# Expert down-projection repacked to 128-partition contraction, with new weight layout, PSUM assignment and buffer sizes

A Trainium2 kernel in raw Bass, reviewed for correctness before it was run.

## The reference

~~~python
import numpy as np
import jax
import jax.numpy as jnp
def _softmax(x, axis=-1):
    return jax.nn.softmax(x, axis=axis)
def _gelu(x):
    return jax.nn.gelu(x, approximate=True)
def _silu(x):
    return jax.nn.silu(x)
def _sigmoid(x):
    return jax.nn.sigmoid(x)
def _layernorm(x, axis=-1, eps=1e-05):
    m = jnp.mean(x, axis=axis, keepdims=True)
    v = jnp.var(x, axis=axis, keepdims=True)
    return (x - m) / jnp.sqrt(v + eps)
def _scatter_add(tgt, idx, src, axis=0):
    return tgt.at[idx].add(src)
def _segment_sum(src, seg, n):
    return jax.ops.segment_sum(src, seg, n)
kernel_name = 'mk_seq_postln_d1_jaxref_r4_8657d5'
def setup_inputs(seed: int=0):
    np.random.seed(seed)
    _w = jnp.asarray
    def _L0_attn_setup():
        import jax, jax.numpy as jnp
        import numpy as np
        H = 16
        EPS_DEN = 1e-06
        def _decay_scan(x, decay, init):
            xT = jnp.moveaxis(x, 2, 0)
            def step(s, xt):
                s = decay * s + xt
                return (s, s)
            _, ys = jax.lax.scan(step, init, xT)
            return jnp.moveaxis(ys, 0, 2)
        def _phi(z):
            return jax.nn.elu(z) + 1.0
        def _reference_tuple_inner(x, w_qkv, w_out, decay_param):
            B, T, Hid = x.shape
            D = Hid // H
            qkv = x @ w_qkv
            q, k, v = jnp.split(qkv, 3, axis=-1)
            def to_bhtd(t):
                return t.reshape(B, T, H, D).transpose(0, 2, 1, 3)
            q = _phi(to_bhtd(q))
            k = _phi(to_bhtd(k))
            v = to_bhtd(v)
            decay = jax.nn.sigmoid(decay_param).reshape(1, H, 1)
            init = jnp.zeros((B, H, D), dtype=x.dtype)
            running_kv = _decay_scan(k * v, decay, init)
            running_ksum = _decay_scan(k, decay, init)
            den = jnp.clip(jnp.sum(q * running_ksum, axis=-1, keepdims=True), EPS_DEN, None)
            out = q * running_kv / den
            out = out.transpose(0, 2, 1, 3).reshape(B, T, Hid) @ w_out
            new_kv = running_kv[:, :, -1, :]
            new_ksum = running_ksum[:, :, -1, :]
            return (out, new_kv, new_ksum)
        key = jax.random.key(seed)
        k1, k2, k3 = jax.random.split(key, 3)
        x = jax.random.normal(k1, (2, 1024, 512), dtype=jnp.float32)
        w_qkv = jax.random.normal(k2, (512, 1536), dtype=jnp.float32) * 0.02
        w_out = jax.random.normal(k3, (512, 512), dtype=jnp.float32) * 0.02
        decay_param = jnp.full((H,), 0.95, dtype=jnp.float32)
        return {'x': x, 'w_qkv': w_qkv, 'w_out': w_out, 'decay_param': decay_param}
    _L0_attn_in = _L0_attn_setup()
    def _L0_ffn_setup():
        import jax, jax.numpy as jnp
        import numpy as np
        E = 64
        K = 6
        CAP = 128
        SCALE = 1.0
        H = 512
        I = 192
        SI = I * 2
        B, S = (2, 256)
        def _moe(x, gate_w, gate_up_proj, down_proj, shared_gate_w, shared_up_w, shared_down_w):
            b, s, h = x.shape
            T = b * s
            xf = x.reshape(T, h)
            scores = jax.nn.softmax(xf @ gate_w.T, axis=-1)
            topk_w, topk_idx = jax.lax.top_k(scores, K)
            topk_w = topk_w * SCALE
            flat_e = topk_idx.reshape(-1)
            order = jnp.argsort(flat_e)
            sorted_e = flat_e[order]
            sorted_tok = (order // K).astype(jnp.int32)
            sorted_w = topk_w.reshape(-1)[order]
            counts = jnp.zeros((E,), jnp.int32).at[flat_e].add(1)
            offsets = jnp.cumsum(counts) - counts
            pos = jnp.arange(T * K, dtype=jnp.int32) - offsets[sorted_e]
            buf_tok = jnp.full((E, CAP), T, jnp.int32).at[sorted_e, pos].set(sorted_tok, mode='drop')
            buf_w = jnp.zeros((E, CAP), x.dtype).at[sorted_e, pos].set(sorted_w, mode='drop')
            xp = jnp.concatenate([xf, jnp.zeros((1, h), x.dtype)], axis=0)
            gx = xp[buf_tok]
            gu = jnp.einsum('ech,ehi->eci', gx, gate_up_proj)
            g, u = jnp.split(gu, 2, axis=-1)
            hid = jax.nn.silu(g) * u
            eo = jnp.einsum('eci,eih->ech', hid, down_proj) * buf_w[..., None]
            routed = jnp.zeros((T + 1, h), x.dtype).at[buf_tok.reshape(-1)].add(eo.reshape(-1, h))[:T]
            shared = jax.nn.silu(xf @ shared_gate_w.T) * (xf @ shared_up_w.T) @ shared_down_w.T
            return (routed + shared).reshape(b, s, h)
        key = jax.random.key(seed)
        ks = jax.random.split(key, 7)
        x = jax.random.normal(ks[0], (B, S, H), jnp.float32)
        gate_w = jax.random.normal(ks[1], (E, H), jnp.float32) * 0.02
        gate_up_proj = jax.random.normal(ks[2], (E, H, 2 * I), jnp.float32) * 0.02
        down_proj = jax.random.normal(ks[3], (E, I, H), jnp.float32) * 0.02
        shared_gate_w = jax.random.normal(ks[4], (SI, H), jnp.float32) * 0.02
        shared_up_w = jax.random.normal(ks[5], (SI, H), jnp.float32) * 0.02
        shared_down_w = jax.random.normal(ks[6], (H, SI), jnp.float32) * 0.02
        return dict(x=x, gate_w=gate_w, gate_up_proj=gate_up_proj, down_proj=down_proj, shared_gate_w=shared_gate_w, shared_up_w=shared_up_w, shared_down_w=shared_down_w)
    _L0_ffn_in = _L0_ffn_setup()
    _d = {'L0_attn_x': _L0_attn_in['x'], 'L0_attn_w_qkv': _L0_attn_in['w_qkv'], 'L0_attn_w_out': _L0_attn_in['w_out'], 'L0_attn_decay_param': _L0_attn_in['decay_param'], 'L0_ffn_gate_w': _L0_ffn_in['gate_w'], 'L0_ffn_gate_up_proj': _L0_ffn_in['gate_up_proj'], 'L0_ffn_down_proj': _L0_ffn_in['down_proj'], 'L0_ffn_shared_gate_w': _L0_ffn_in['shared_gate_w'], 'L0_ffn_shared_up_w': _L0_ffn_in['shared_up_w'], 'L0_ffn_shared_down_w': _L0_ffn_in['shared_down_w']}
    _x0 = _d['L0_attn_x']
    _d['L0_attn_x'] = jax.random.normal(jax.random.fold_in(jax.random.key(seed), 1), (1, 4096, 512), dtype=_x0.dtype)
    del _x0
    return _d
def reference(L0_attn_x, L0_attn_w_qkv, L0_attn_w_out, L0_attn_decay_param, L0_ffn_gate_w, L0_ffn_gate_up_proj, L0_ffn_down_proj, L0_ffn_shared_gate_w, L0_ffn_shared_up_w, L0_ffn_shared_down_w):
    def _L0_attn_ref(x, w_qkv, w_out, decay_param):
        import jax, jax.numpy as jnp
        import numpy as np
        H = 16
        EPS_DEN = 1e-06
        def _decay_scan(x, decay, init):
            xT = jnp.moveaxis(x, 2, 0)
            def step(s, xt):
                s = decay * s + xt
                return (s, s)
            _, ys = jax.lax.scan(step, init, xT)
            return jnp.moveaxis(ys, 0, 2)
        def _phi(z):
            return jax.nn.elu(z) + 1.0
        def _reference_tuple_inner(x, w_qkv, w_out, decay_param):
            B, T, Hid = x.shape
            D = Hid // H
            qkv = x @ w_qkv
            q, k, v = jnp.split(qkv, 3, axis=-1)
            def to_bhtd(t):
                return t.reshape(B, T, H, D).transpose(0, 2, 1, 3)
            q = _phi(to_bhtd(q))
            k = _phi(to_bhtd(k))
            v = to_bhtd(v)
            decay = jax.nn.sigmoid(decay_param).reshape(1, H, 1)
            init = jnp.zeros((B, H, D), dtype=x.dtype)
            running_kv = _decay_scan(k * v, decay, init)
            running_ksum = _decay_scan(k, decay, init)
            den = jnp.clip(jnp.sum(q * running_ksum, axis=-1, keepdims=True), EPS_DEN, None)
            out = q * running_kv / den
            out = out.transpose(0, 2, 1, 3).reshape(B, T, Hid) @ w_out
            new_kv = running_kv[:, :, -1, :]
            new_ksum = running_ksum[:, :, -1, :]
            return (out, new_kv, new_ksum)
        return _reference_tuple_inner(x, w_qkv, w_out, decay_param)[0]
    def _L0_ffn_ref(x, gate_w, gate_up_proj, down_proj, shared_gate_w, shared_up_w, shared_down_w):
        import jax, jax.numpy as jnp
        import numpy as np
        E = 64
        K = 6
        CAP = 128
        SCALE = 1.0
        H = 512
        I = 192
        SI = I * 2
        B, S = (2, 256)
        def _moe(x, gate_w, gate_up_proj, down_proj, shared_gate_w, shared_up_w, shared_down_w):
            b, s, h = x.shape
            T = b * s
            xf = x.reshape(T, h)
            scores = jax.nn.softmax(xf @ gate_w.T, axis=-1)
            topk_w, topk_idx = jax.lax.top_k(scores, K)
            topk_w = topk_w * SCALE
            flat_e = topk_idx.reshape(-1)
            order = jnp.argsort(flat_e)
            sorted_e = flat_e[order]
            sorted_tok = (order // K).astype(jnp.int32)
            sorted_w = topk_w.reshape(-1)[order]
            counts = jnp.zeros((E,), jnp.int32).at[flat_e].add(1)
            offsets = jnp.cumsum(counts) - counts
            pos = jnp.arange(T * K, dtype=jnp.int32) - offsets[sorted_e]
            buf_tok = jnp.full((E, CAP), T, jnp.int32).at[sorted_e, pos].set(sorted_tok, mode='drop')
            buf_w = jnp.zeros((E, CAP), x.dtype).at[sorted_e, pos].set(sorted_w, mode='drop')
            xp = jnp.concatenate([xf, jnp.zeros((1, h), x.dtype)], axis=0)
            gx = xp[buf_tok]
            gu = jnp.einsum('ech,ehi->eci', gx, gate_up_proj)
            g, u = jnp.split(gu, 2, axis=-1)
            hid = jax.nn.silu(g) * u
            eo = jnp.einsum('eci,eih->ech', hid, down_proj) * buf_w[..., None]
            routed = jnp.zeros((T + 1, h), x.dtype).at[buf_tok.reshape(-1)].add(eo.reshape(-1, h))[:T]
            shared = jax.nn.silu(xf @ shared_gate_w.T) * (xf @ shared_up_w.T) @ shared_down_w.T
            return (routed + shared).reshape(b, s, h)
        return _moe(x, gate_w, gate_up_proj, down_proj, shared_gate_w, shared_up_w, shared_down_w)
    x = L0_attn_x
    x = _layernorm(x + _L0_attn_ref(x, L0_attn_w_qkv, L0_attn_w_out, L0_attn_decay_param), axis=-1)
    x = _layernorm(x + _L0_ffn_ref(x, L0_ffn_gate_w, L0_ffn_gate_up_proj, L0_ffn_down_proj, L0_ffn_shared_gate_w, L0_ffn_shared_up_w, L0_ffn_shared_down_w), axis=-1)
    return x
_drawn_inputs = setup_inputs
def setup_inputs(seed=0):
    import zlib
    import numpy as np
    out = dict(_drawn_inputs(seed))
    spreads = {'L0_attn_decay_param': (0.949999988079071, 0.6)}
    factors = {'L0_attn_w_qkv': 8.0,
     'L0_attn_w_out': 8.0,
     'L0_ffn_gate_w': 8.0,
     'L0_ffn_gate_up_proj': 8.0,
     'L0_ffn_down_proj': 8.0}
    for name, (base, spread) in spreads.items():
        noise = np.random.default_rng([zlib.crc32(name.encode()), seed]).standard_normal(out[name].shape)
        drawn = base * np.exp(spread * noise) if base else spread * noise
        out[name] = jnp.asarray(drawn.astype(out[name].dtype))
    for name, factor in factors.items():
        out[name] = (out[name] * factor).astype(out[name].dtype)
    return out
~~~

## The kernel before

This version passed the check below.

Parts that the change does not touch are left out, as marked.

~~~python
from contextlib import ExitStack
import numpy as np
import concourse.bass as bass
from concourse import mybir
F32 = mybir.dt.float32
F32R = mybir.dt.float32r
BF16 = mybir.dt.bfloat16
U32 = mybir.dt.uint32
ALU = mybir.AluOpType
ACT = mybir.ActivationFunctionType
AX = mybir.AxisListType
P = 128
HEADS = 16
TOP_K = 6
CAP = 128
HALF = 32
BIG = 1 << 19
LOWEST, HIGHEST = -3.0e38, 3.0e38
EPS_NORM = 1e-5
EPS_DEN = 1e-6
class Map:
    def __init__(self, nc, start, end):
        self.nc, self.at, self.end = nc, start, end
    def place(self, name, shape, dt=F32):
        size = int(np.prod(shape[1:])) * (2 if dt == BF16 else 4)
        offset = self.at
        self.at += (size + 31) // 32 * 32
        assert self.at <= self.end, (name, self.at, self.end)
        return self.nc.alloc_sbuf_tensor_at(name, shape, dt, offset=offset)
def three(a_hi, a_lo, b_hi, b_lo):
    return [(a_hi, b_hi), (a_hi, b_lo), (a_lo, b_hi)]
def build(nc, x, x_t, w_qkv, w_out, decay_param, gate_t, w_gu, w_down, sg_t, su_t, sd_t, out):
    T, D = x.shape
    E, _, _, GU = w_gu.shape
    I = GU // 2
    SI = sg_t.shape[1]
    BT = 512
    NB = T // BT
    NJ = BT // P
    NT = T // P
    KC = D // P
    SC = SI // P
    IH = I // 2
    SLOTS = E * CAP
    HW = D // HEADS
    TAIL = 4
    EARLY = NB - TAIL
    SET = 1
    NG, ND, NXG, AHEAD = 4, 3, 6, 4
    STEPS = NB * KC
    UNITS = 2 * SC + NJ // 2
    assert SC < NJ and KC == NJ and SI == GU and NB % 2 == 0
    x1_dram = nc.dram_tensor("x1_rows", (T, D + E), F32, kind="Internal").ap()
    x1t_dram = nc.dram_tensor("x1_turned", (NB, P, KC, BT), F32, kind="Internal").ap()
    acc_dram = [nc.dram_tensor(f"acc_rows{i}", (T, D), F32, kind="Internal").ap() for i in range(2)]
    table_dram = nc.dram_tensor("slot_table", (SLOTS, 1), U32, kind="Internal").ap()
    table_v = table_dram.rearrange("(s e) w -> s (e w)", e=E)
    wq_v = w_qkv.rearrange("(k p) n -> p k n", p=P)
    start, end = (nc.sbuf_base + 31) // 32 * 32, nc.sbuf_usable_end
    both = Map(nc, start, end)
    ident = both.place("ident", [P, P])
    minus_half = both.place("minus_half", [P, 1])
    table_sb = both.place("table_sb", [P, E], U32)
    stats = both.place("stats", [P, 6])
    mv = [both.place(f"mv{i}", [P, 2]) for i in range(4)]
    rstd = [both.place(f"rstd{i}", [P, 1]) for i in range(4)]
    shift = [both.place(f"shift{i}", [P, 1]) for i in range(4)]
    FRING = 8
    fin_sum, fin_mean, fin_square, fin_rstd, fin_shift = [both.place(f"fin_{s}", [P, FRING])
                                                          for s in ("sum", "mean", "square", "rstd", "shift")]
    wgu_at = [both.at + 4 * i * KC * GU for i in range(2)]
    wgu_buf = [both.place(f"wgu{i}", [P, KC, GU]) for i in range(2)]
    wdn_buf = [both.place(f"wdn{i}", [IH, 2, D]) for i in range(2)]
    att = Map(nc, both.at, end)
    wqkv_hi = att.place("wqkv_hi", [P, 3 * KC, KC, P], F32R)
    wqkv_lo = att.place("wqkv_lo", [P, 3 * KC, KC, P], F32R)
    x_stage = [att.place(f"x_stage{i}", [P, BT]) for i in range(2)]
    x_hi = [att.place(f"x_hi{i}", [P, KC, BT], F32R) for i in range(2)]
    x_lo = [att.place(f"x_lo{i}", [P, KC, BT], F32R) for i in range(2)]
    projected_end = att.at
    e_sb = [att.place(f"e{i}", [P, BT]) for i in range(2)]
    relu_sb = att.place("relu", [P, BT])
    phi_k = att.place("phi_k", [P, BT])
    kv = att.place("kv", [P, BT])
    run_k = att.place("run_k", [P, BT])
# ... lines 86 to 149 left out
    su_lo = over_lo.place("su_lo", [P, KC, SI], F32R)
    sg_lo = over_lo.place("sg_lo", [P, KC, SI], F32R)
    hid_lo = over_lo.place("hid_lo", [P, SC, BT], F32R)
    over_hi = Map(nc, hi_at, lo_at)
    x1t_lo = over_hi.place("x1t_lo", [P, KC, BT], F32R)
    sg_hi = over_hi.place("sg_hi", [P, KC, SI], F32R)
    hid_hi = over_hi.place("hid_hi", [P, SC, BT], F32R)
    silu_s = over_hi.place("silu_s", [P, BT])
    hid_s = over_hi.place("hid_s", [P, BT])
    tanh_s = Map(nc, xs_at, x_at).place("tanh_s", [P, BT])
    x1t_stage = Map(nc, x_at, x_at + half).place("x1t_stage", [P, KC, BT])
    x1t_hi = Map(nc, x_at + 2 * half, x_at + 3 * half).place("x1t_hi", [P, KC, BT], F32R)
    sd_hi = Map(nc, x_at + half, x_at + 2 * half).place("sd_hi", [P, SC, D], F32R)
    sd_lo = Map(nc, x_at + 3 * half, x_at + 4 * half).place("sd_lo", [P, SC, D], F32R)
    shared_stage = Map(nc, both.at - 2 * 4 * (KC * GU + 2 * D), both.at)
    sg_stage = shared_stage.place("sg_stage", [P, KC, SI])
    su_stage = shared_stage.place("su_stage", [P, KC, SI])
    sd_stage = shared_stage.place("sd_stage", [P, SC, D])
    late = Map(nc, projected_end, kept_from)
    wgu_at += [late.at + 4 * i * KC * GU for i in range(NG - 2)]
    wgu_buf += [late.place(f"wgu{i}", [P, KC, GU]) for i in range(2, NG)]
    wgu_lo = [Map(nc, at, at + 4 * KC * GU).place(f"wgu_lo{i}", [P, KC, GU], F32R) for i, at in enumerate(wgu_at)]
    wdn_buf += [late.place(f"wdn{i}", [IH, 2, D]) for i in range(2, ND)]
    assert late.at <= projected_end + 8 * 4 * BT
    shared_rows = [late.place(f"shared_rows{b}", [P, NJ, D]) for b in range(EARLY - SET)]
    late_rows_at = late.at
    xg = [late.place(f"xg{i}", [P, D + E]) for i in range(NXG - 2)]
    xgt_hi = [late.place(f"xgt_hi{i}", [P, KC, P], F32R) for i in range(2)]
    xgt_lo = [late.place(f"xgt_lo{i}", [P, KC, P], F32R) for i in range(2)]
    eo = [Map(nc, x_at + 2 * half - 4 * D, x_at + 2 * half).place("eo0", [P, D]),
          Map(nc, xs_at + 4 * BT, xs_at + 8 * BT).place("eo1", [P, D]),
          Map(nc, x_at + 4 * half - 4 * D, x_at + 4 * half).place("eo2", [P, D])]
    tanh_e = late.place("tanh_e", [P, I])
    silu_e = late.place("silu_e", [P, I])
    hid_e = [late.place(f"hid_e{i}", [P, I]) for i in range(2)]
    hid_et = [late.place(f"hid_et{i}", [IH, 2, P]) for i in range(2)]
    assert late.at <= kept_from
    late.end = end
    wgu_hi = [late.place(f"wgu_hi{i}", [P, KC, GU], F32R) for i in range(2)]
    xg += [late.place(f"xg{i}", [P, D + E]) for i in range(NXG - 2, NXG)]
    fin_map = Map(nc, both.at - 2 * 4 * (KC * GU + 2 * D), both.at)
    fin_sb = [fin_map.place(f"fin{i}", [P, NJ, D]) for i in range(2)]
    NFA, NFB = 6, 5
    fin_map = Map(nc, projected_end, projected_end + 8 * 4 * BT)
    fin_sb += [fin_map.place(f"fin{i}", [P, NJ, D]) for i in range(2, 4)]
    fin_map = Map(nc, late_rows_at, end)
    fin_sb += [fin_map.place(f"fin{i}", [P, NJ, D]) for i in range(4, NFA)]
    odd_sb = [fin_map.place(f"odd{i}", [P, NJ, D]) for i in range(NFB)]
    squares = [Map(nc, x_at + 2 * half - 4 * D, x_at + 2 * half).place("squares0", [P, D]),
               Map(nc, x_at + 4 * half - 4 * D, x_at + 4 * half).place("squares1", [P, D])]
    NE, NEO = E, len(eo)
    PARTS = (1, 2, 0)
    stage_items = [("qkv", 0, 0), ("x", 2, 0), ("x", 3, 0)]
    stage_items += [("qkv", c, n) for c in range(KC) for n in range(3) if c + n]
    stage_items += [("out", k, 0) for k in range(KC)]
    NSTAGE = len(stage_items)
    qkv_staged = {(c, n): m + 1 for m, (kind, c, n) in enumerate(stage_items) if kind == "qkv"}
    x_staged = {c: m + 1 for m, (kind, c, n) in enumerate(stage_items) if kind == "x"}
    FIRST_SPLITS = 5
    STAGED_FROM = {}
# ... lines 210 to 215 left out
    OUT = {(2, 2): 0, (3, 0): 1, (3, 1): 2, (3, 2): 3}
    DIVIDE = {(1, 0): 0, (1, 1): 1, (1, 2): 2, (2, 0): 3}
# ... lines 218 to 228 left out
    WARM = 26
    LAST = NT - NJ
    HOT = LAST - 1
    AMONG_LAST = 8
    done = AMONG_LAST
    BEFORE_EXPERTS = (1, 3, 1)
    HEAD = 2
# ... lines 236 to 246 left out
    UNITS_LEFT = TAIL * UNITS
    EARLY_AFTER = {**{i: 1 for i in range(8, 14)}, **{i: 1 for i in range(16, 22)}, **{i: 1 for i in range(24, 28)}}
# ... lines 249 to 256 left out
    NFIN = len(fin_order)
# ... lines 258 to 261 left out
        return fin_no[block_order[m], NJ - 1]
    def odd_loads_ahead(n):
        return [m for m in range(NFB, NB) if n == min(k for k in stores if k >= last_fin(m - NFB) - 2)]
    def fin_loads_behind(n):
        return [m for m in range(NFA, NB) if n == min(k for k in stores if k >= last_fin(m - NFA) + 2)]
    eo_slot = [e % NEO for e in range(NE)]
    rows_take = {}
    with ExitStack() as ctx:
        def sem(name):
            return ctx.enter_context(nc.semaphore(name))
        def sems(name, n):
            return [sem(f"{name}{i}") for i in range(n)]
        banks = [ctx.enter_context(nc.psum_tensor(f"bank{i}", [P, 512], F32)) for i in range(8)]
        proj_ps, turn_ps, rows_ps, small_ps, count_ps = banks[0:3], banks[3], banks[4], banks[5], banks[7]
        send_ps = [banks[6], banks[4]]
        xg_ps, gu_ps, ht_ps, eo_ps = banks[3], banks[4:6], banks[6], banks[7]
        hot_ps = banks[6]
        decay_in, gate_in, table_moved, shared_in = sem("decay_in"), sem("gate_in"), sem("table_moved"), sem("shared_in")
        TABLE_CLEARED, TABLE_IN = 16, 32
        stage_in, x_in, xres_in = sems("stage_in", NJ), sems("x_in", 2), sems("xres_in", 2)
        x1_out, acc_out, x1t_out, score_out = sems("x1_out", NJ), sems("acc_out", NJ), sems("x1t_out", 2), sems("score_out", 2)
        scattered = sem("scattered")
        position_done, expert_is_done, hot_built, hot_mm, table_done = (
            sem("position_done"), sem("expert_is_done"), sem("hot_built"), sem("hot_mm"), sem("table_done"))
        SCALED, ROUNDED = 1, 2
        TABLE_READ, TABLE_TURNED, TABLE_JOINED = 1, 2, 3
        gu_in, dn_in, xg_in, rows_added = sems("gu_in", NG), sems("dn_in", ND), sems("xg_in", NXG), sems("rows_added", 2)
        zeroed, shared_out, x1t_in = sem("zeroed"), sems("shared_out", SET), sem("x1t_in")
        fin_in, odd_in, fin_out = sems("fin_in", NFA), sems("odd_in", NFB), sems("fin_out", NFA)
        consts = sem("consts")
        norm_done = sem("norm_done")
        EPS_ADDED, ROOTED, SHIFTED = 1, 2, 3
# ... lines 294 to 313 left out
        KEPT, REPLACED = 1, 2
# ... lines 315 to 325 left out
        C_IDENT, C_BEFORE, C_SUM, C_LANES, C_HALF, C_TOKEN, C_TABLE, C_ZEROS, C_PADS, C_HOT = 2, 10, 13, 19, 20, 21, 22, 23, 24, 26
# ... lines 327 to 341 left out
        def _(sp):
# ... lines 343 to 366 left out
            def load_xres(b, j):
                i = b * NJ + j
                if i >= 2:
                    sp.wait_ge(x1_added, i - 1)
                sp.dma_start(xres[i % 2][:, :], x[i * P:(i + 1) * P, :]).then_inc(xres_in[i % 2], 16)
            def load_gate_up(e):
                if e >= NG:
                    sp.wait_ge(gu_mm, e - NG + 1)
                sp.dma_start(wgu_buf[e % NG][:, :, :], w_gu[e]).then_inc(gu_in[e % NG], 16)
            def load_down(e):
                if e >= ND:
                    sp.wait_ge(eo_mm, e - ND + 1)
                sp.dma_start(wdn_buf[e % ND][:, :, :], w_down[e]).then_inc(dn_in[e % ND], 16)
            def clear_sums(b):
                dst = acc_dram[1][b * BT:(b + 1) * BT, :].rearrange("(p r) (n w) -> p (r n) w", p=P, w=P)
                sp.dma_start(dst, zeros[:, :].unsqueeze(1).to_broadcast([P, BT * D // P // P, P])).then_inc(zeroed, 16)
            def set_sums(b):
                sp.wait_ge(rows_copied, NJ * (b + 1))
                dst = acc_dram[1][b * BT:(b + 1) * BT, :].rearrange("(j p) d -> p j d", p=P)
                sp.dma_start(dst, shared_rows[b][:, :, :]).then_inc(shared_out[b], 16)
            def store_turned(i):
                sp.wait_ge(x1t_done, i + 1)
                sp.dma_start(x1t_dram[i // NJ, :, :, i % NJ * P:(i % NJ + 1) * P], x1t_sb[i % 2][:, :, :]).then_inc(x1t_out[i % 2], 16)
            def store_x1(i):
                sp.wait_ge(applied, i + 1)
# ... lines 392 to 506 left out
            def load_odd(m):
# ... lines 508 to 511 left out
                sp.dma_start(odd_sb[m % NFB][:, :, :], src).then_inc(odd_in[m % NFB], 16)
            sp.wait_ge(eo_done, NE)
            sp.wait_ge(rows_added[0], 16 * NE // 2)
            sp.wait_ge(rows_added[1], 16 * NE // 2)
# ... lines 516 to 536 left out
        def _(act):
            def stage_split(m):
                kind, c, n = stage_items[m]
                act.wait_ge(stage_in[m % NJ], 16 * (m // NJ + 1))
                if kind == "qkv":
                    act.copy(wqkv_hi[:, 3 * c + n, :, :], x1_sb[m % NJ][:, :].rearrange("p (k n) -> p k n", k=KC)).then_inc(stage_hi, 1)
                elif kind == "x":
                    act.copy(x_hi[0][:, c, :], x1_sb[m % NJ][:, :]).then_inc(stage_hi, 1)
                else:
                    act.copy(wout_hi[:, c, :], x1_sb[m % NJ][:, :]).then_inc(stage_hi, 1)
            def split_x(b, k):
                n = x_load_no(b, k)
                act.wait_ge(x_in[n % 2], 16 * (n // 2 + 1))
                if b >= 2:
                    act.wait_ge(q_mm, KC * (b - 1))
                act.copy(x_hi[b % 2][:, k, :], x_stage[n % 2][:, :]).then_inc(x_hi_done, 1)
            def feature_parts(s, q):
                ps = proj_ps[2 if q else 0]
# ... lines 555 to 564 left out
            def split_att():
                while att_at[0] < divided[0]:
# ... lines 567 to 569 left out
                    if n >= KC:
                        act.wait_ge(out_mm, NJ * (n // KC))
                    act.copy(att_hi[:, n % KC, :], num[n % len(num)][:, :]).then_inc(att_hi_done, 1)
            def apply(n, buf):
                act.wait_ge(norm_done, 3 * n + SHIFTED)
                i = n % len(mv)
                act.activation(buf, buf, ACT.Identity, bias=shift[i][:, 0:1], scale=rstd[i][:, 0:1]).then_inc(applied, 1)
            def mix(it, c, at):
                if divide_at(it, c, at) is not None:
# ... lines 579 to 582 left out
            def scale_score(i):
                act.wait_ge(r_sum_done, i + 1)
                act.wait_ge(e_route_done, i + 1)
                if i >= 2:
                    act.wait_ge(score_out[i % 2], 16 * (i // 2))
                act.activation(score[i % 2][:, :], e_route[:, :], ACT.Copy, scale=r_sum[:, 0:1]).then_inc(score_done, 1)
            def apply_x1(i):
                apply(i, x1_sb[x1_slot(i)][:, :])
            def copy_turned(i):
                act.wait_ge(turn_mm, i + 1)
                if i >= 2:
                    act.wait_ge(score_mm, i - 1)
                    act.wait_ge(x1t_out[i % 2], 16 * (i // 2))
                act.copy(x1t_sb[i % 2][:, :, :], turn_ps[:, :].rearrange("p (k t) -> p k t", k=KC)).then_inc(x1t_done, 1)
            def rden_high(b):
                act.wait_ge(rden_done, b + 1)
                if b:
                    act.wait_ge(rden_part_done, b)
                act.copy(rden_hi[:, :], rden[:, :]).then_inc(rden_hi_done, 1)
            def copy_logits(i):
                act.wait_ge(score_mm, i + 1)
                act.wait_ge(consts, C_PADS)
                if i:
                    act.wait_ge(any_done, i)
                act.copy(logits[:, 0:E], small_ps[:, 0:E]).then_inc(logits_done, 1)
                act.wait_ge(top_done, i + 1)
                act.activation(neg_max[:, :], top_v[:, 0:1], ACT.Copy, scale=-1.0).then_inc(neg_max_done, 1)
                act.wait_ge(neg_max_done, i + 1)
                if i:
# ... lines 612 to 615 left out
            def split_shared(n, name, hi, view):
                act.wait_ge(shared_in, 16 * 3)
                act.wait_ge(q_mm, KC * (NB - 1) + n + 2)
                act.copy(hi[:, :, :], view[:, :, :]).then_inc(shared_hi_done, 1)
            def split_x1t(b):
                act.wait_ge(x1t_in, 16 * (b + 1))
# ... lines 622 to 624 left out
                for k in range(KC):
                    act.copy(x1t_hi[:, k, :], x1t_stage[:, k, :]).then_inc(x1t_hi_done, 1)
            def load_x1t(b):
                last_tile = b * NJ + NJ - 1
# ... lines 629 to 633 left out
            def unit():
                b, part = divmod(unit_at[0], UNITS)
                unit_at[0] += 1
                if part < 2 * SC:
                    c = part // 2
                    n = SC * b + c
                    if part % 2 == 0:
# ... lines 641 to 643 left out
                        ps = proj_ps[(unit_take(b) + part) % 3]
                        act.activation(tanh_s[:, :], ps[:, :], ACT.Tanh, scale=0.5).then_inc(tanh_done, 1)
                        if part == 0 and b + 1 < NB:
                            load_x1t(b + 1)
                    else:
                        act.wait_ge(hid_s_done, n + 1)
                        if b:
                            act.wait_ge(down_mm, NJ * b)
                        act.copy(hid_hi[:, c, :], hid_s[:, :]).then_inc(hid_hi_done, 1)
                    return
                if part == 2 * SC and b + 1 < NB:
                    split_x1t(b + 1)
                pair = part - 2 * SC
                for j in (2 * pair, 2 * pair + 1) if b < EARLY else ():
# ... lines 658 to 664 left out
                    if b >= len(shared_rows) and j == 0:
                        act.wait_ge(shared_out[b - len(shared_rows)], 16)
                    act.copy(shared_rows[b % len(shared_rows)][:, j, :], proj_ps[rows_take[b, j] % 3][:, :]).then_inc(rows_copied, 1)
            def step(it, c):
                tile, before_tile = tile_of(it, c), tile_of(it, c - 1)
# ... lines 670 to 698 left out
                act.wait_ge(run_kv_done, s + 1)
                act.copy(state[:, c, 1:2], run_kv[:, BT - 1:BT]).then_inc(state_done, 1)
                if it == 0:
                    for m in STAGED_FROM[c, 2]:
# ... lines 703 to 711 left out
            act.wait_ge(decay_in, 16)
            act.activation(decay[:, :], decay[:, :], ACT.Exp, scale=-1.0).then_inc(exp_decay, 1)
            for it in range(NB):
                for c in range(KC):
# ... lines 716 to 755 left out
            def split_rows(e):
                act.wait_ge(xgt_mm, e + 1)
                if e >= 2:
                    act.wait_ge(gu_mm, e - 1)
                act.copy(xgt_hi[e % 2][:, :, :], xg_ps[:, :].rearrange("p (k s) -> p k s", k=KC)).then_inc(xgt_hi_done, 1)
            def split_expert(e):
                act.wait_ge(gu_in[e % NG], 16 * (e // NG + 1))
                if e >= 2:
                    act.wait_ge(gu_mm, e - 1)
                act.copy(wgu_hi[e % 2][:, :, :], wgu_buf[e % NG][:, :, :]).then_inc(wgu_hi_done, 1)
            def scale_rows(e):
                act.wait_ge(eo_mm, e + 1)
                if e >= NEO:
                    act.wait_ge(rows_added[e % 2], 16 * ((e - NEO) // 2 + 1))
                act.activation(eo[eo_slot[e]][:, :], eo_ps[:, :], ACT.Copy, scale=xg[e % NXG][:, D + e:D + e + 1]).then_inc(eo_done, 1)
            for _ in range(BEFORE_EXPERTS[0]):
                unit()
            act.wait_ge(rest_mm, NT)
            act.wait_ge(out_mm, NT)
            act.wait_ge(hot_mm, NT - HOT)
            act.wait_ge(scattered, 16 * TOP_K * HOT)
            for lane in range(2):
                act.wait_ge(x1t_out[lane], 16 * NT // 2)
            for lane in range(NJ):
                act.wait_ge(x1_out[lane], 16 * NT // NJ)
                act.wait_ge(acc_out[lane], 16 * NT // NJ)
            for e in range(2):
# ... lines 783 to 788 left out
            for e in range(NE):
                act.wait_ge(gu_mm, e + 1)
                if e:
                    act.wait_ge(silu_e_done, e)
                act.activation(tanh_e[:, :], gu_ps[e % 2][:, 0:I], ACT.Tanh, scale=0.5).then_inc(tanh_e_done, 1)
                if e + 1 < NE:
                    split_rows(e + 1)
                if e + 2 < NE:
                    split_expert(e + 2)
                if e:
                    scale_rows(e - 1)
                for _ in range(fills_of[e]):
                    unit()
                act.wait_ge(ht_mm, e + 1)
                if e >= 2:
                    act.wait_ge(eo_mm, e - 1)
                act.copy(hid_et[e % 2][:, :, :], ht_ps[0:IH, 0:2 * P].rearrange("p (h s) -> p h s", h=2)).then_inc(hid_et_done, 1)
            scale_rows(NE - 1)
            added = [0]
            def fin_rows(n):
                b, j = fin_order[n]
                return fin_sb[fin_place[b] % NFA][:, j, :]
            def square_tile(n):
                i = n % FRING
                act.wait_ge(fin_mean_done, n + 1)
                if n >= 2:
                    act.wait_ge(fin_squared, n - 1)
                act.activation(squares[n % 2][:, :], fin_rows(n), ACT.Square, bias=fin_mean[:, i:i + 1],
                               accum_out=fin_square[:, i:i + 1]).then_inc(fin_squared, 1)
            def apply_tile(n):
                i = n % FRING
                act.wait_ge(fin_shift_done, n + 1)
                act.activation(fin_rows(n), fin_rows(n), ACT.Identity, bias=fin_shift[:, i:i + 1],
                               scale=fin_rstd[:, i:i + 1]).then_inc(fin_applied, 1)
            def finish_tile():
                n = added[0]
# ... lines 825 to 838 left out
        def _(dve):
# ... lines 840 to 1262 left out
            for e in range(NE):
                ps = gu_ps[e % 2]
                dve.wait_ge(tanh_e_done, e + 1)
                if e:
                    dve.wait_ge(hid_e_done, e)
                dve.scalar_tensor_tensor(out=silu_e[:, :], in0=tanh_e[:, :], scalar=1.0, in1=ps[:, 0:I],
                                         op0=ALU.add, op1=ALU.mult).then_inc(silu_e_done, 1)
# ... lines 1270 to 1272 left out
                dve.scalar_tensor_tensor(out=hid_e[e % 2][:, :], in0=silu_e[:, :], scalar=0.5, in1=ps[:, I:GU],
                                         op0=ALU.mult, op1=ALU.mult).then_inc(hid_e_done, 1)
                if e + 1 < NE:
                    split_rows(e + 1)
# ... lines 1277 to 1297 left out
        def _(pool):
            per_chunk = P // HW
            pool.memset(ident[:, :], 0.0).then_inc(consts, 1)
            pool.wait_ge(consts, 1)
            pool.affine_select(out=ident[:, :], in_=ident[:, :], compare_op=ALU.not_equal, fill=1.0, base=0,
# ... lines 1303 to 1312 left out
            pool.iota(expert_no[:, :], pattern=[[1, E]], base=0, channel_multiplier=0,
                      allow_small_or_imprecise_dtypes=True).then_inc(consts, 1)
            pool.wait_ge(consts, 8)
            pool.tensor_scalar(expert_no[:, :], expert_no[:, :], -1.0 / P, None, ALU.mult).then_inc(consts, 1)
# ... lines 1317 to 1328 left out
            pool.iota(col_head.rearrange("p (k h w) -> p k h w", k=KC, h=per_chunk), pattern=[[per_chunk, KC], [1, per_chunk], [0, HW]],
                      base=0, channel_multiplier=0, allow_small_or_imprecise_dtypes=True).then_inc(consts, 1)
            pool.iota(lane_head.rearrange("p (r h) -> p r h", h=HEADS), pattern=[[0, P // HEADS], [1, HEADS]], base=0,
                      channel_multiplier=0, allow_small_or_imprecise_dtypes=True).then_inc(consts, 1)
            pool.iota(lane_low.rearrange("p (j r h) -> p j r h", j=NJ, r=2), pattern=[[0, NJ], [-1, 2], [0, HEADS]], base=0,
                      channel_multiplier=0, allow_small_or_imprecise_dtypes=True).then_inc(consts, 1)
            pool.memset(minus_half[:, :], -0.5).then_inc(consts, 1)
            pool.iota(tokens[:, :], pattern=[[P, NT]], base=0, channel_multiplier=1).then_inc(consts, 1)
# ... lines 1337 to 1339 left out
            pool.iota(slot_no[:, :], pattern=[[1, P]], base=0, channel_multiplier=0,
                      allow_small_or_imprecise_dtypes=True).then_inc(consts, 1)
            pool.iota(left_here[:, :], pattern=[[0, 1]], base=P, channel_multiplier=-1,
                      allow_small_or_imprecise_dtypes=True).then_inc(consts, 1)
            pool.wait_ge(consts, C_HOT)
            def norm(n):
# ... lines 1346 to 1358 left out
            def scatter(i):
# ... lines 1360 to 1362 left out
                for k in range(TOP_K):
                    pool.indirect_dma_start(
                        table_dram, bass.IndirectOffsetOnAxis(slot_of[:, i, k:k + 1], 0), tokens[:, i:i + 1], None,
                        bounds_check=SLOTS - 1, oob_is_err=False).then_inc(scattered, 16)
            def step(it, c):
                before_tile = tile_of(it, c - 1)
# ... lines 1369 to 1387 left out
            def gather(e):
                if e >= NXG:
                    pool.wait_ge(eo_done, e - NXG + 1)
                pool.indirect_dma_start(
                    xg[e % NXG][:, :], None, x1_dram, bass.IndirectOffsetOnAxis(table_sb[:, e:e + 1], 0),
                    bounds_check=T - 1, oob_is_err=False).then_inc(xg_in[e % NXG], 16)
            def add_rows(e):
                pool.wait_ge(eo_done, e + 1)
                if e == 1:
                    for b in range(SET):
# ... lines 1398 to 1400 left out
                pool.indirect_dma_start(
                    acc_dram[e % 2], bass.IndirectOffsetOnAxis(table_sb[:, e:e + 1], 0), eo[eo_slot[e]][:, :], None,
                    bounds_check=T - 1, oob_is_err=False, compute_op=ALU.add).then_inc(rows_added[e % 2], 16)
            pool.wait_ge(rest_mm, NT)
            pool.wait_ge(out_mm, NT)
# ... lines 1406 to 1447 left out
        def _(pe):
            def chain(out_ap, products, first=True, final=True):
                for i, (a, b) in enumerate(products):
                    mm = pe.matmul(out_ap, a, b, start=first and i == 0, stop=final and i == len(products) - 1)
                return mm
            def project(s, it, c, n, done):
# ... lines 1454 to 1458 left out
                for k in range(KC):
# ... lines 1460 to 1463 left out
                    mm = chain(proj_ps[take % 3][:, :], three(wqkv_hi[:, i, k, :], wqkv_lo[:, i, k, :], x_hi[it % 2][:, k, :],
                                                             x_lo[it % 2][:, k, :]), first=k == 0, final=k == KC - 1)
                mm.then_inc(done, 1)
            def spread(b, part):
                n = b * KC + part
# ... lines 1469 to 1475 left out
                if part >= 2:
                    pe.wait_ge(div_done, n - 1)
                pe.matmul(send_ps[part % 2][:, :], head_send[:, part, :], rden_parts[:, :], start=True, stop=True).then_inc(send_mm, 1)
            def out_rows(i):
                b, j = divmod(i, NJ)
# ... lines 1481 to 1485 left out
                for k in range(KC):
                    pe.wait_ge(att_lo_done, KC * b + k + 1)
                    mm = chain(rows_ps[:, :], three(att_hi[:, k, tok], att_lo[:, k, tok], wout_hi[:, k, :], wout_lo[:, k, :]),
                               first=k == 0, final=k == KC - 1)
                mm.then_inc(out_mm, 1)
            def sums(b, gated):
                pe.wait_ge(consts, C_SUM)
# ... lines 1493 to 1497 left out
                for k in range(KC):
                    heads = head_cols[:, k, :, :].rearrange("p r h -> p (r h)")
                    for j in range(NJ):
                        mm = pe.matmul(small_ps[j * HALF:(j + 1) * HALF, 0:P], heads, qk[(b * KC + k) % len(qk)][:, j * P:(j + 1) * P],
                                       start=k == 0, stop=k == KC - 1)
                mm.then_inc(heads_mm, 1)
            def count_before(i):
                pe.wait_ge(any_done, i + 1)
# ... lines 1506 to 1513 left out
            def count_rest(i):
                pe.wait_ge(placed_done, i + 1)
                pe.matmul(count_ps[:, 0:E], not_before[:, :], any_choice[i % 2][:, :], start=False, stop=True,
                          skip_group_check=True).then_inc(rest_mm, 1)
            def table_add(i):
                n = i - HOT
# ... lines 1520 to 1523 left out
                for k in range(TOP_K):
                    for part in parts:
                        first = n == 0 and k == 0 and part is parts[0]
                        mm = pe.matmul(hot_ps[:, 0:E], slot_is[n % 2][:, k, :], part[:, k, :], start=first, stop=True,
                                       skip_group_check=not first)
                mm.then_inc(hot_mm, 1)
            def turn_x1(i):
                pe.wait_ge(applied, i + 1)
# ... lines 1532 to 1534 left out
                for k in range(KC):
                    mm = pe.transpose(turn_ps[:, k * P:(k + 1) * P], x1_sb[x1_slot(i)][:, k * P:(k + 1) * P], ident[:, :])
                mm.then_inc(turn_mm, 1)
            def gate(i, summed):
                pe.wait_ge(x1t_done, i + 1)
# ... lines 1540 to 1542 left out
                elif i:
                    pe.wait_ge(logits_done, i)
                chain(small_ps[:, 0:E], [(x1t_sb[i % 2][:, k, :], gate_sb[:, k, :]) for k in range(KC)]).then_inc(score_mm, 1)
            def mix(it, c, at):
                part = divide_at(it, c, at)
# ... lines 1548 to 1556 left out
            def unit():
                b, part = divmod(unit_at[0], UNITS)
                unit_at[0] += 1
                if part < 2 * SC:
# ... lines 1561 to 1568 left out
                    for k in range(KC):
                        products += three(w_hi[:, k, cols], w_lo[:, k, cols], x1t_hi[:, k, :], x1t_lo[:, k, :])
                    chain(proj_ps[take % 3][:, :], products).then_inc(u_mm if part % 2 else g_mm, 1)
                    return
                pair = (2 * (part - 2 * SC), 2 * (part - 2 * SC) + 1)
                pe.wait_ge(shared_split, 2 + SC)
                for late_chunk in (False, True):
                    for j in pair:
# ... lines 1577 to 1586 left out
                        if late_chunk:
                            mm.then_inc(down_mm, 1)
            def step(it, c):
                tile, before_tile = tile_of(it, c), tile_of(it, c - 1)
# ... lines 1591 to 1649 left out
            def turn_rows(e):
                pe.wait_ge(xg_in[e % NXG], 16 * (e // NXG + 1))
                if e:
                    pe.wait_ge(xgt_lo_done, e)
                for k in range(KC):
                    mm = pe.transpose(xg_ps[:, k * P:(k + 1) * P], xg[e % NXG][:, k * P:(k + 1) * P], ident[:, :])
                mm.then_inc(xgt_mm, 1)
            def down(e):
                pe.wait_ge(hid_et_done, e + 1)
                pe.wait_ge(dn_in[e % ND], 16 * (e // ND + 1))
                if e:
                    pe.wait_ge(eo_done, e)
                chain(eo_ps[:, :], [(hid_et[e % 2][:, k, :], wdn_buf[e % ND][:, k, :]) for k in range(2)]).then_inc(eo_mm, 1)
            for _ in range(BEFORE_EXPERTS[0]):
                unit()
            table_add(NT - 1)
            for _ in range(BEFORE_EXPERTS[1]):
                unit()
            pe.wait_ge(x1t_done, NT)
            pe.wait_ge(table_done, TABLE_JOINED)
            pe.wait_ge(score_done, NT)
            turn_rows(0)
            for _ in range(BEFORE_EXPERTS[2]):
                unit()
            for e in range(NE):
                pe.wait_ge(xgt_lo_done, e + 1)
                pe.wait_ge(wgu_lo_done, e + 1)
                if e >= 2:
                    pe.wait_ge(hid_e_done, e - 1)
                products = []
                for k in range(KC):
                    products += three(xgt_hi[e % 2][:, k, :], xgt_lo[e % 2][:, k, :], wgu_hi[e % 2][:, k, :], wgu_lo[e % NG][:, k, :])
                chain(gu_ps[e % 2][:, 0:GU], products).then_inc(gu_mm, 1)
                if e + 1 < NE:
                    turn_rows(e + 1)
                if e:
                    down(e - 1)
                for _ in range(fills_of[e]):
                    unit()
                pe.wait_ge(hid_e_done, e + 1)
                if e:
                    pe.wait_ge(hid_et_done, e)
                for k in range(2):
                    mm = pe.transpose(ht_ps[0:IH, k * P:(k + 1) * P], hid_e[e % 2][:, k * IH:(k + 1) * IH], ident[:, :])
                mm.then_inc(ht_mm, 1)
            down(NE - 1)
            for i in range(HEAD, UNITS_LEFT):
                unit()
def kernel(**inputs):
    import concourse.bacc as bacc
    from concourse.bass_utils import run_bass_kernel_spmd
    a = {name: np.asarray(v) for name, v in inputs.items()}
    x = a["L0_attn_x"]
    B, T, D = x.shape
    rows = x.reshape(B * T, D)
    gu, down = a["L0_ffn_gate_up_proj"], a["L0_ffn_down_proj"]
    experts, inner = gu.shape[0], down.shape[1] // 2
    gu = gu.reshape(experts, D // P, P, -1).transpose(0, 2, 1, 3)
    down = down.reshape(experts, 2, inner, D).transpose(0, 2, 1, 3)
    decay = np.repeat(a["L0_attn_decay_param"], D // HEADS).reshape(D // P, P).T
    arrays = {
        "x": rows, "x_t": rows.T, "w_qkv": a["L0_attn_w_qkv"], "w_out": a["L0_attn_w_out"],
        "decay_param": decay, "gate_t": a["L0_ffn_gate_w"].T,
        "w_gu": gu, "w_down": down,
        "sg_t": a["L0_ffn_shared_gate_w"].T, "su_t": a["L0_ffn_shared_up_w"].T, "sd_t": a["L0_ffn_shared_down_w"].T,
    }
    arrays = {name: np.ascontiguousarray(v) for name, v in arrays.items()}
    nc = bacc.Bacc("TRN2", target_bir_lowering=False, num_devices=1)
    aps = {name: nc.dram_tensor(name, v.shape, mybir.dt.from_np(v.dtype), kind="ExternalInput").ap()
           for name, v in arrays.items()}
    out = nc.dram_tensor("out", (B * T, D), F32, kind="ExternalOutput").ap()
# ... lines 1721 to 1724 left out
~~~

## The change

The inner width of 192 used to be contracted as two chunks of 96 partitions over all 512 columns. The new version splits the output into two 256-column halves. Each half gets one full 128-row product and one 64-row remainder, and the two remainders sit on opposite halves of the array and write different PSUM banks. The host packs the down weights as `[128, 768]` to match, which shrinks each weight buffer from 4096 to 3072 bytes per partition. The hidden-activation transposes move into the spent gate/up bank, so banks 6 and 7 can serve as one paired output.

~~~diff
--- before.py
+++ after.py
@@ -39,18 +39,20 @@
     NJ = BT // P
     NT = T // P
     KC = D // P
     SC = SI // P
-    IH = I // 2
+    IB = I - P
+    DH = D // 2
+    DN = D + DH
     SLOTS = E * CAP
     HW = D // HEADS
     TAIL = 4
     EARLY = NB - TAIL
     SET = 1
     NG, ND, NXG, AHEAD = 4, 3, 6, 4
     STEPS = NB * KC
     UNITS = 2 * SC + NJ // 2
-    assert SC < NJ and KC == NJ and SI == GU and NB % 2 == 0
+    assert SC < NJ and KC == NJ and SI == GU and NB % 2 == 0 and 2 * IB == P
     x1_dram = nc.dram_tensor("x1_rows", (T, D + E), F32, kind="Internal").ap()
     x1t_dram = nc.dram_tensor("x1_turned", (NB, P, KC, BT), F32, kind="Internal").ap()
     acc_dram = [nc.dram_tensor(f"acc_rows{i}", (T, D), F32, kind="Internal").ap() for i in range(2)]
     table_dram = nc.dram_tensor("slot_table", (SLOTS, 1), U32, kind="Internal").ap()
@@ -69,9 +71,9 @@
     fin_sum, fin_mean, fin_square, fin_rstd, fin_shift = [both.place(f"fin_{s}", [P, FRING])
                                                           for s in ("sum", "mean", "square", "rstd", "shift")]
     wgu_at = [both.at + 4 * i * KC * GU for i in range(2)]
     wgu_buf = [both.place(f"wgu{i}", [P, KC, GU]) for i in range(2)]
-    wdn_buf = [both.place(f"wdn{i}", [IH, 2, D]) for i in range(2)]
+    wdn_buf = [both.place(f"wdn{i}", [P, DN]) for i in range(2)]
     att = Map(nc, both.at, end)
     wqkv_hi = att.place("wqkv_hi", [P, 3 * KC, KC, P], F32R)
     wqkv_lo = att.place("wqkv_lo", [P, 3 * KC, KC, P], F32R)
     x_stage = [att.place(f"x_stage{i}", [P, BT]) for i in range(2)]
@@ -160,17 +162,17 @@
     x1t_stage = Map(nc, x_at, x_at + half).place("x1t_stage", [P, KC, BT])
     x1t_hi = Map(nc, x_at + 2 * half, x_at + 3 * half).place("x1t_hi", [P, KC, BT], F32R)
     sd_hi = Map(nc, x_at + half, x_at + 2 * half).place("sd_hi", [P, SC, D], F32R)
     sd_lo = Map(nc, x_at + 3 * half, x_at + 4 * half).place("sd_lo", [P, SC, D], F32R)
-    shared_stage = Map(nc, both.at - 2 * 4 * (KC * GU + 2 * D), both.at)
+    shared_stage = Map(nc, both.at - 2 * 4 * (KC * GU + DN), both.at)
     sg_stage = shared_stage.place("sg_stage", [P, KC, SI])
     su_stage = shared_stage.place("su_stage", [P, KC, SI])
     sd_stage = shared_stage.place("sd_stage", [P, SC, D])
     late = Map(nc, projected_end, kept_from)
     wgu_at += [late.at + 4 * i * KC * GU for i in range(NG - 2)]
     wgu_buf += [late.place(f"wgu{i}", [P, KC, GU]) for i in range(2, NG)]
     wgu_lo = [Map(nc, at, at + 4 * KC * GU).place(f"wgu_lo{i}", [P, KC, GU], F32R) for i, at in enumerate(wgu_at)]
-    wdn_buf += [late.place(f"wdn{i}", [IH, 2, D]) for i in range(2, ND)]
+    wdn_buf += [late.place(f"wdn{i}", [P, DN]) for i in range(2, ND)]
     assert late.at <= projected_end + 8 * 4 * BT
     shared_rows = [late.place(f"shared_rows{b}", [P, NJ, D]) for b in range(EARLY - SET)]
     late_rows_at = late.at
     xg = [late.place(f"xg{i}", [P, D + E]) for i in range(NXG - 2)]
@@ -181,14 +183,14 @@
           Map(nc, x_at + 4 * half - 4 * D, x_at + 4 * half).place("eo2", [P, D])]
     tanh_e = late.place("tanh_e", [P, I])
     silu_e = late.place("silu_e", [P, I])
     hid_e = [late.place(f"hid_e{i}", [P, I]) for i in range(2)]
-    hid_et = [late.place(f"hid_et{i}", [IH, 2, P]) for i in range(2)]
+    hid_et = [late.place(f"hid_et{i}", [P, 2, P]) for i in range(2)]
     assert late.at <= kept_from
     late.end = end
     wgu_hi = [late.place(f"wgu_hi{i}", [P, KC, GU], F32R) for i in range(2)]
     xg += [late.place(f"xg{i}", [P, D + E]) for i in range(NXG - 2, NXG)]
-    fin_map = Map(nc, both.at - 2 * 4 * (KC * GU + 2 * D), both.at)
+    fin_map = Map(nc, both.at - 2 * 4 * (KC * GU + DN), both.at)
     fin_sb = [fin_map.place(f"fin{i}", [P, NJ, D]) for i in range(2)]
     NFA, NFB = 6, 5
     fin_map = Map(nc, projected_end, projected_end + 8 * 4 * BT)
     fin_sb += [fin_map.place(f"fin{i}", [P, NJ, D]) for i in range(2, 4)]
@@ -270,12 +272,14 @@
         def sem(name):
             return ctx.enter_context(nc.semaphore(name))
         def sems(name, n):
             return [sem(f"{name}{i}") for i in range(n)]
-        banks = [ctx.enter_context(nc.psum_tensor(f"bank{i}", [P, 512], F32)) for i in range(8)]
+        banks = [ctx.enter_context(nc.psum_tensor(f"bank{i}", [P, 512], F32)) for i in range(6)]
+        bank_pair = ctx.enter_context(nc.psum_tensor("bank_pair", [P, 2, 512], F32))
+        banks += [bank_pair[:, 0, :], bank_pair[:, 1, :]]
         proj_ps, turn_ps, rows_ps, small_ps, count_ps = banks[0:3], banks[3], banks[4], banks[5], banks[7]
         send_ps = [banks[6], banks[4]]
-        xg_ps, gu_ps, ht_ps, eo_ps = banks[3], banks[4:6], banks[6], banks[7]
+        xg_ps, gu_ps, eo_ps = banks[3], banks[4:6], bank_pair[:, :, 0:DH]
         hot_ps = banks[6]
         decay_in, gate_in, table_moved, shared_in = sem("decay_in"), sem("gate_in"), sem("table_moved"), sem("shared_in")
         TABLE_CLEARED, TABLE_IN = 16, 32
         stage_in, x_in, xres_in = sems("stage_in", NJ), sems("x_in", 2), sems("xres_in", 2)
@@ -375,9 +379,9 @@
                 sp.dma_start(wgu_buf[e % NG][:, :, :], w_gu[e]).then_inc(gu_in[e % NG], 16)
             def load_down(e):
                 if e >= ND:
                     sp.wait_ge(eo_mm, e - ND + 1)
-                sp.dma_start(wdn_buf[e % ND][:, :, :], w_down[e]).then_inc(dn_in[e % ND], 16)
+                sp.dma_start(wdn_buf[e % ND][:, :], w_down[e]).then_inc(dn_in[e % ND], 16)
             def clear_sums(b):
                 dst = acc_dram[1][b * BT:(b + 1) * BT, :].rearrange("(p r) (n w) -> p (r n) w", p=P, w=P)
                 sp.dma_start(dst, zeros[:, :].unsqueeze(1).to_broadcast([P, BT * D // P // P, P])).then_inc(zeroed, 16)
             def set_sums(b):
@@ -766,9 +770,9 @@
             def scale_rows(e):
                 act.wait_ge(eo_mm, e + 1)
                 if e >= NEO:
                     act.wait_ge(rows_added[e % 2], 16 * ((e - NEO) // 2 + 1))
-                act.activation(eo[eo_slot[e]][:, :], eo_ps[:, :], ACT.Copy, scale=xg[e % NXG][:, D + e:D + e + 1]).then_inc(eo_done, 1)
+                act.activation(eo[eo_slot[e]][:, :].rearrange("p (h d) -> p h d", h=2), eo_ps, ACT.Copy, scale=xg[e % NXG][:, D + e:D + e + 1]).then_inc(eo_done, 1)
             for _ in range(BEFORE_EXPERTS[0]):
                 unit()
             act.wait_ge(rest_mm, NT)
             act.wait_ge(out_mm, NT)
@@ -801,9 +805,9 @@
                     unit()
                 act.wait_ge(ht_mm, e + 1)
                 if e >= 2:
                     act.wait_ge(eo_mm, e - 1)
-                act.copy(hid_et[e % 2][:, :, :], ht_ps[0:IH, 0:2 * P].rearrange("p (h s) -> p h s", h=2)).then_inc(hid_et_done, 1)
+                act.copy(hid_et[e % 2][:, :, :], gu_ps[e % 2][:, 0:2 * P].rearrange("p (h s) -> p h s", h=2)).then_inc(hid_et_done, 1)
             scale_rows(NE - 1)
             added = [0]
             def fin_rows(n):
                 b, j = fin_order[n]
@@ -1658,9 +1662,15 @@
                 pe.wait_ge(hid_et_done, e + 1)
                 pe.wait_ge(dn_in[e % ND], 16 * (e // ND + 1))
                 if e:
                     pe.wait_ge(eo_done, e)
-                chain(eo_ps[:, :], [(hid_et[e % 2][:, k, :], wdn_buf[e % ND][:, k, :]) for k in range(2)]).then_inc(eo_mm, 1)
+                w = wdn_buf[e % ND]
+                for h in range(2):
+                    pe.matmul(eo_ps[:, h, :], hid_et[e % 2][:, h, :], w[:, h * DH:(h + 1) * DH], start=True, stop=False)
+                for h in range(2):
+                    rows = slice((1 - h) * IB, (2 - h) * IB)
+                    mm = pe.matmul(eo_ps[:, h, :], hid_et[e % 2][rows, 1 - h, :], w[rows, D:DN], start=False, stop=True)
+                mm.then_inc(eo_mm, 1)
             for _ in range(BEFORE_EXPERTS[0]):
                 unit()
             table_add(NT - 1)
             for _ in range(BEFORE_EXPERTS[1]):
@@ -1674,9 +1684,9 @@
             for e in range(NE):
                 pe.wait_ge(xgt_lo_done, e + 1)
                 pe.wait_ge(wgu_lo_done, e + 1)
                 if e >= 2:
-                    pe.wait_ge(hid_e_done, e - 1)
+                    pe.wait_ge(hid_et_done, e - 1)
                 products = []
                 for k in range(KC):
                     products += three(xgt_hi[e % 2][:, k, :], xgt_lo[e % 2][:, k, :], wgu_hi[e % 2][:, k, :], wgu_lo[e % NG][:, k, :])
                 chain(gu_ps[e % 2][:, 0:GU], products).then_inc(gu_mm, 1)
@@ -1688,10 +1698,10 @@
                     unit()
                 pe.wait_ge(hid_e_done, e + 1)
                 if e:
                     pe.wait_ge(hid_et_done, e)
-                for k in range(2):
-                    mm = pe.transpose(ht_ps[0:IH, k * P:(k + 1) * P], hid_e[e % 2][:, k * IH:(k + 1) * IH], ident[:, :])
+                for h in range(2):
+                    mm = pe.transpose(gu_ps[e % 2][:, h * P:(h + 1) * P], hid_e[e % 2][:, h * IB:h * IB + P], ident[:, :])
                 mm.then_inc(ht_mm, 1)
             down(NE - 1)
             for i in range(HEAD, UNITS_LEFT):
                 unit()
@@ -1702,11 +1712,13 @@
     x = a["L0_attn_x"]
     B, T, D = x.shape
     rows = x.reshape(B * T, D)
     gu, down = a["L0_ffn_gate_up_proj"], a["L0_ffn_down_proj"]
-    experts, inner = gu.shape[0], down.shape[1] // 2
+    experts, half = gu.shape[0], D // 2
     gu = gu.reshape(experts, D // P, P, -1).transpose(0, 2, 1, 3)
-    down = down.reshape(experts, 2, inner, D).transpose(0, 2, 1, 3)
+    inner = down.shape[1] - P
+    ends = np.concatenate([down[:, :inner, half:], down[:, P:, :half]], axis=1)
+    down = np.concatenate([down[:, :P, :half], down[:, inner:, half:], ends], axis=2)
     decay = np.repeat(a["L0_attn_decay_param"], D // HEADS).reshape(D // P, P).T
     arrays = {
         "x": rows, "x_t": rows.T, "w_qkv": a["L0_attn_w_qkv"], "w_out": a["L0_attn_w_out"],
         "decay_param": decay, "gate_t": a["L0_ffn_gate_w"].T,
~~~

## The check

The check is the build for the chip, then a run in the instruction-level simulator with its race detector on. The run must end, and the outputs must be finite and agree with the reference within bounds. The ways it can end:

A. it passes
B. a data race: two accesses to the same memory (SBUF, PSUM or DRAM) that nothing orders, a PSUM bank conflict among them
C. a semaphore race: a wait that different increments can meet, or an increment or clear that is not ordered with a wait and can change what the wait sees
D. deadlock or hang: instructions wait on each other for ever, whether the build finds the cycle, the simulator stops, or the run times out
E. NaN or inf turns up in an output or on the way
F. wrong values: finite, but they differ from the reference by more than the check allows
G. a read of memory that was never written or still holds another tile's data, or an access out of bounds
H. the build refuses the kernel: no space, an operand or instruction that the hardware rules do not allow, or a check of the builder such as low-precision accumulation
I. the chip stops the program with an error

## The review, before the run

**Down-projection algebra: safe.** `hid_et[:,0]` holds inner rows 0..127 and `hid_et[:,1]` holds rows 64..191.
- Half 0 multiplies rows 0..127 by `down[:, :P, :half]`. It then takes partitions 64..127 of the second transpose (rows 128..191) against `down[:, P:, :half]`.
- Half 1 multiplies rows 64..191, then partitions 0..63 of the first transpose (rows 0..63) against `down[:, :inner, half:]`.
- Every row and column pair is counted once. The DMA shape `[128, 768]` matches the packed array.

**PSUM groups: safe.** The two open groups lie in different banks. By the Trainium skill's "PSUM — Partial Sum Buffer", a start clears bits in its own bank only. The 64-row operands start at partitions 0 and 64, and both operands of each product agree. ScalarE reads both banks in one `[P, 2, 256]` pattern, and `down(e)` waits for `eo_done` of the previous expert.

**Bank 4/5 reuse: safe.** The transposes overwrite `gu_ps[e % 2]` after `hid_e_done, e + 1`, which follows the tanh and both VectorE reads. The next projection into that bank waits `hid_et_done, e - 1`, exactly the copy for expert e-2.

**Bank 6/7 handover: safe.** `table_done, TABLE_JOINED` precedes the first `down(0)`.

**Deadlock: none found.** PE trip e needs the ACT copy of trip e-2. That copy needs transposes already issued and `eo_mm` of e-3.

**`hid_et` reuse: safe.** The copy for e waits `eo_mm, e - 1`, so `down(e-2)` is finished.

**Shared staging: safe.** It needs 3 × 6144 = 18432 bytes, and 8·(1536+768) = 18432 fits exactly. `fin0` and `fin1` need 16384.

**SBUF map after `projected_end`: least trusted.**
- Two `wgu` buffers take 12288 bytes. `wdn_buf[2]` used to take 4096, so `shared_rows[0]` began at +16384.
- It now takes 3072, so `shared_rows[0]` begins at +15360. The assertion `late.at <= projected_end + 8 * 4 * BT` still holds, because it is only an upper bound.
- The finishing buffers `fin2` and `fin3` were not moved relative to `projected_end`. `Map(nc, projected_end, projected_end + 8 * 4 * BT)` still puts `fin3` at +8192..+16384.
- Bytes +15360..+16384 therefore belong both to `fin3[:, 3, 256:512]` and to `shared_rows[0][:, 0, 0:256]`.

**Are both live at once?** `shared_rows` has `EARLY - SET` = 3 slots.
- Block 0 uses slot 0 and is stored by `set_sums`. Block 3 then reuses the slot (`b % len(shared_rows)`).
- Only blocks below `SET` are stored to DRAM, so block 3's rows must stay in SBUF until its finishing tiles add them.
- `EARLY_AFTER` sums to 16, one per early tile, spread over tail units 8..27. In ascending order, block 3 is finished after units 24..27.
- `fin3` is among the first six load places and carries an earlier block. Its load, its in-place additions and its normalisation all overwrite that KiB first.

Tile 0 of block 3 then adds another block's finished values to columns 0..255 in place of the shared-expert output. Many experts have probably filled their 128 slots by block 3, so the residual is often of order one and so is the error. LayerNorm spreads it over the 128 whole rows, well beyond rounding.

**Race or wrong value?** The old ScalarE write precedes the load through `sp.wait_ge(eo_done, NE)`. If block 3 comes late, the adding engine has already waited on `fin_in[3]` for the earlier block. ScalarE's in-place apply lies many tiles back, behind the unit waits. The accesses are then ordered and the race detector has nothing to report. If the omitted finishing order took block 3 first, the load would race with the read. Ascending order is more likely.

**Other shifts.** `xg`, `xgt_*` and `wgu_hi` move down 1024 bytes relative to the attention buffers. The visible waits on `out_mm`, `x1_out`, `x1t_out` and `scattered` appear to cover this. Nothing there is left unwritten: all 128 partitions of `hid_et` and the weights are filled.

Chances: A 8%, B 19%, C 1%, D 2%, E 1%, F 63%, G 2%, H 3%, I 1%.

Forecast: F

## The result

The version read memory that it had not written, or went out of bounds.

~~~text
RuntimeError: Attempt to read data for sbuf tensor shared_rows0_183 (id: 140) accessed memory that's potentially conflicting with
  - fin3_210 (line 29, 
~~~

## The repair

A later version passed the same check. Against the failing version:

~~~diff
--- before.py
+++ after.py
@@ -167,18 +167,19 @@
     sg_stage = shared_stage.place("sg_stage", [P, KC, SI])
     su_stage = shared_stage.place("su_stage", [P, KC, SI])
     sd_stage = shared_stage.place("sd_stage", [P, SC, D])
     late = Map(nc, projected_end, kept_from)
     wgu_at += [late.at + 4 * i * KC * GU for i in range(NG - 2)]
     wgu_buf += [late.place(f"wgu{i}", [P, KC, GU]) for i in range(2, NG)]
     wgu_lo = [Map(nc, at, at + 4 * KC * GU).place(f"wgu_lo{i}", [P, KC, GU], F32R) for i, at in enumerate(wgu_at)]
     wdn_buf += [late.place(f"wdn{i}", [P, DN]) for i in range(2, ND)]
     assert late.at <= projected_end + 8 * 4 * BT
+    late.at = projected_end + 8 * 4 * BT
     shared_rows = [late.place(f"shared_rows{b}", [P, NJ, D]) for b in range(EARLY - SET)]
     late_rows_at = late.at
     xg = [late.place(f"xg{i}", [P, D + E]) for i in range(NXG - 2)]
     xgt_hi = [late.place(f"xgt_hi{i}", [P, KC, P], F32R) for i in range(2)]
     xgt_lo = [late.place(f"xgt_lo{i}", [P, KC, P], F32R) for i in range(2)]
     eo = [Map(nc, x_at + 2 * half - 4 * D, x_at + 2 * half).place("eo0", [P, D]),
           Map(nc, xs_at + 4 * BT, xs_at + 8 * BT).place("eo1", [P, D]),
           Map(nc, x_at + 4 * half - 4 * D, x_at + 4 * half).place("eo2", [P, D])]
     tanh_e = late.place("tanh_e", [P, I])
~~~

## Why

The fault is a stale overlay in SBUF. Shrinking one buffer moved a second buffer down, under a third whose place is fixed.

The arithmetic starts at `projected_end`, in bytes per partition. `late` places two `wgu` buffers of 4 × 384 × 4 = 6144 bytes, which ends at +12288. It then places `wdn_buf[2]`.
- Before the change that was `[IH, 2, D]`, 4096 bytes, so `late.at` was +16384. This equals `8 * 4 * BT` exactly.
- After the change it is `[P, DN]` with `DN` = 768, 3072 bytes, so `late.at` is +15360.

`shared_rows[0]` is placed next and therefore begins 1024 bytes lower.

`fin2` and `fin3` did not follow. `fin_map = Map(nc, projected_end, projected_end + 8 * 4 * BT)` still puts `fin2` at +0..+8192 and `fin3` at +8192..+16384. Bytes +15360..+16384 thus belong to `fin3[:, 3, 256:512]` and to `shared_rows[0][:, 0, 0:256]`.

The guard `assert late.at <= projected_end + 8 * 4 * BT` only bounds `late.at` from above. The old layout met it with equality, and that equality kept the two buffers apart. At +15360 the assertion still holds.

`shared_rows` has `EARLY - SET` = 3 slots. Block 0 is copied out by `set_sums`, and block 3 takes slot 0 again through `b % len(shared_rows)`. Of the early blocks only those below `SET` go to DRAM this way, so block 3's rows have to stay in SBUF for the finishing phase, when `fin3` comes into use.

The simulator's message names this pair: a read for `shared_rows0_183` touched memory "potentially conflicting with" `fin3_210`. The read was refused because of whose bytes these were, so the run stopped before any output was compared.

The repair is one line, `late.at = projected_end + 8 * 4 * BT`, placed after the assertion. It starts `shared_rows[0]` exactly where `fin3` ends and leaves a hole of 1024 bytes. `late_rows_at` and the buffers placed after it move up by the same amount, back to their old distance from `projected_end`. This cures the fault: the ranges are now disjoint, so it does not merely quiet the check.

The repair changes nothing else, and the repaired version passed. Apart from the smaller size it gives `wdn_buf[2]`, the new weight packing is therefore not the cause, and neither are the 64-row remainder products, the transposes in the gate/up banks, the paired bank and the changed waits. Nor are the edits from `2 * D` to `DN` in the two maps that end at `both.at`, which were made consistently.

Some things stay open. The message is cut off and does not name the reading instruction. The finishing addition of block 3 is the likely one, but its lines and the order of blocks are left out. Whether the race detector would also have objected, and how wrong the output would have been, was not run.

## On a chip

Very probably harmful: the skill page "SBUF — State Buffer" describes an operand as a start address with steps and counts, so nothing in it tells a chip which tensor owns the bytes. If `fin3` is filled before block 3's rows are added, 256 columns of one 128-row tile get another buffer's data, and the LayerNorm carries the error over those whole rows. This rests on the address arithmetic in the code and on an order of finishing that is only partly visible; not run.

## The review in hindsight

The review found the cause exactly: the 1024 shared bytes, the two slices, the upper-bound assertion and block 3's reuse of slot 0. It still forecast F and gave G 2%.

The step that went wrong is the choice posed in "Race or wrong value?". It weighed only a race against a wrong result; its claim that "the race detector has nothing to report" is not contradicted by the message. G was closed by "Nothing there is left unwritten", which covers only one part of that case. Another part is a read of bytes that still hold another tile's data, and two `place` calls over the same bytes, with one buffer written before the other's contents are read, lead to just that. Every buffer placed through `Map` is a separately named tensor from `alloc_sbuf_tensor_at`. Once the review held that `fin3` overwrites the KiB before `shared_rows[0]` is read, the ownership check was bound to come before the comparison of outputs.

One smaller step was unsupported: "carries an earlier block". If blocks take the finishing places in plain ascending order, the fourth place, `fin3`, falls to block 3 itself. The conclusion that the KiB is overwritten first survives, because that load too would come before the addition.

## What to carry to other kernels

When a buffer in a hand-placed memory map changes size, recompute the start of everything placed after it, and compare it with every other map laid over the same range by a fixed address. An assertion with `<=` does not protect an overlay that depends on equality; keep it and then set the cursor to the boundary explicitly, as the repair does. In this simulator, a read of a tensor whose bytes another named tensor has taken can be refused at the read, so such an overlap can show up before any comparison of values.
